# A change to a kernel

A Trainium2 kernel in raw Bass. Each change is traced through the code before it is run; then its result is given, and at the end why.

## The inputs

From the reference program:

~~~python
kernel_name = 'mk_adj_resnorm_d2_adj_r2_8f942a'
_drawn_inputs = setup_inputs
def setup_inputs(seed: int=0):
    np.random.seed(seed)
    _w = jnp.asarray
    def _rec_inputs():
        import jax
        import jax.numpy as jnp
        _gk = jax.random.key(seed)
        x = -0.000929 + 1 * jax.random.normal(jax.random.fold_in(_gk, 1), (8192, 128), jnp.float32)
        _a = jax.random.bernoulli(jax.random.fold_in(_gk, 2), 0.000244141, (8192, 8192))
        _a = jnp.logical_or(_a, jnp.swapaxes(_a, -1, -2))
        _a = jnp.logical_or(_a, jnp.eye(8192, dtype=bool))
        _af = _a.astype(jnp.float32)
        adj = _af
        return (x, adj)
    x, adj = _rec_inputs()
    def _L0_gnn_setup():
        import jax, jax.numpy as jnp
        import numpy as np
        N = 4096
        F_IN = 128
        H = 2
        DH = 64
        NEG = -1000000000.0
        key = jax.random.key(seed)
        k1, k2, k3, k4, k5 = jax.random.split(key, 5)
        node_features = jax.random.normal(k1, (N, F_IN), dtype=jnp.float32)
        adj = (jax.random.uniform(k2, (N, N)) < 32.0 / N).astype(jnp.float32)
        adj = jnp.maximum(adj, jnp.eye(N, dtype=jnp.float32))
        W = jax.random.normal(k3, (H, F_IN, DH), dtype=jnp.float32) * 0.1
        a_self = jax.random.normal(k4, (H, DH), dtype=jnp.float32) * 0.1
        a_neigh = jax.random.normal(k5, (H, DH), dtype=jnp.float32) * 0.1
        bias = jnp.zeros((H * DH,), dtype=jnp.float32)
        return {'node_features': node_features, 'adj_matrix': adj, 'W': W, 'a_self': a_self, 'a_neigh': a_neigh, 'bias': bias}
    _L0_gnn_all = _L0_gnn_setup()
    _L0_gnn_in = {k: v for k, v in _L0_gnn_all.items() if k in ('W', 'a_self', 'a_neigh', 'bias')}
    del _L0_gnn_all
    def _L1_gnn_setup():
        import jax, jax.numpy as jnp
        import numpy as np
        N, D = (4096, 128)
        EDGE_PROB = 0.005
        COS_EPS = 1e-08
        key = jax.random.key(seed)
        kx, ka = jax.random.split(key)
        x = jax.random.normal(kx, (N, D), dtype=jnp.float32)
        adj = (jax.random.uniform(ka, (N, N)) < EDGE_PROB).astype(jnp.float32)
        return {'t': jnp.float32(0.0), 'x': x, 'adj': adj, 'alpha': jnp.float32(0.5), 'beta': jnp.float32(1.0)}
    _L1_gnn_all = _L1_gnn_setup()
    _L1_gnn_in = {k: v for k, v in _L1_gnn_all.items() if k in ('t', 'alpha', 'beta')}
    del _L1_gnn_all
    return {'x': x, 'adj': adj, 'L0_gnn_W': _L0_gnn_in['W'], 'L0_gnn_a_self': _L0_gnn_in['a_self'], 'L0_gnn_a_neigh': _L0_gnn_in['a_neigh'], 'L0_gnn_bias': _L0_gnn_in['bias'], 'L1_gnn_t': _L1_gnn_in['t'], 'L1_gnn_alpha': _L1_gnn_in['alpha'], 'L1_gnn_beta': _L1_gnn_in['beta']}
def setup_inputs(seed=0):
    import zlib
    import numpy as np
    out = dict(_drawn_inputs(seed))
    spreads = {'L0_gnn_bias': (0.0, 0.1)}
    factors = {}
    for name, (base, spread) in spreads.items():
        noise = np.random.default_rng([zlib.crc32(name.encode()), seed]).standard_normal(out[name].shape)
        drawn = base * np.exp(spread * noise) if base else spread * noise
        out[name] = jnp.asarray(drawn.astype(out[name].dtype))
    for name, factor in factors.items():
        out[name] = (out[name] * factor).astype(out[name].dtype)
    return out
~~~

## The kernel

This version passes the check below. Parts that the changes do not touch are left out, as marked.

~~~python
from contextlib import ExitStack
import concourse.bass as bass
from concourse import mybir
from concourse.alu_op_type import AluOpType as ALU
ACT = mybir.ActivationFunctionType
F32 = mybir.dt.float32
F16 = mybir.dt.float16
I32 = mybir.dt.int32
U32 = mybir.dt.uint32
BF16 = mybir.dt.bfloat16
AX_X = mybir.AxisListType.X
RMAX = bass.bass_isa.ReduceOp.max
P = 128
LN_EPS = 1e-5
NORM_FLOOR = 1e-8
SPLIT = 4096.0
def graph_layers_kernel(nc, x, adj, W, a_self, a_neigh, bias, t_in, alpha, beta, out):
    N, D = x.shape
    H, _, DH = W.shape
    NT = N // P
    GB = 4
    GW = GB * P
    NG = N // GW
    CJ = 4
    RING = 4
    CYC = CJ * RING
    TURNS = NT // CYC
    WC = D + H
    VC = 3 * WC + 1
    XC = 2 * D + 2
    DC = 2 * D
    AC = DC + D + 1
# ... lines 33 to 36 left out
    QT = 4
    NQ = NT // QT
    BITS = 16
    WPT = P // BITS
# ... lines 41 to 60 stand in the diff
        def sb(name, shape, dt):
            return ctx.enter_context(nc.sbuf_tensor(name, shape, dt))
        def sem(name):
            return ctx.enter_context(nc.semaphore(name))
        psum = ctx.enter_context(nc.psum_tensor("psum", [P, 8, 512], F32))
        ring = sb("ring", [P, RING, CJ, GW], F32)
        ring_bf = ring[:].bitcast(BF16).rearrange("p r t (w e) -> p r t w e", e=2)
        nodes = sb("nodes", [P, NT, ROW], F32)
        rnorm, dis = nodes[:, :, D], nodes[:, :, D + 1]
        TABLE = NT * (VC + 1) // 2
        arena = sb("arena", [P, TABLE + N], F32)
        V = arena[:, 0:TABLE].bitcast(BF16).rearrange("p (t c) -> p t c", c=VC + 1)
# ... lines 73 to 89 stand in the diff
        w_exp = carve(GB * SLOTS, I32)
        w_top = carve(GB * SLOTS, I32)
        found = carve(GB * LEVELS * SLOTS)
        wide = sb("wide", [P, NT * WC], F32)
        G = wide[:].rearrange("p (t c) -> p t c", c=WC)
# ... lines 95 to 109 stand in the diff
        words = edge
        xT = edge
        ta = sb("ta", [P, GB, D], F32)
        tb = sb("tb", [P, GB, D], F32)
# ... lines 114 to 122 stand in the diff
        ones16 = sb("ones16", [P, P], F16)
        bias_bc = sb("bias_bc", [P, D], F32)
        total_bc = sb("total_bc", [P, D], F32)
        a_bc = bias_bc
        deg = sb("deg", [P, NT], F32)
# ... lines 128 to 136 stand in the diff
        node_q = sb("node_q", [P, GB], F32)
        sm = sb("sm", [P, 40], F32)
        shorts = sm[:, 38:39]
        smax, negmax = sm[:, 0:H], sm[:, 2:2 + H]
        alpha_t, beta_t = sm[:, 4:5], sm[:, 5:6]
        neg_beta, neg_abs, c0 = sm[:, 6:7], sm[:, 7:8], sm[:, 8:9]
        beta_scale, sig, neg_sig, n_c0, sig_s = sm[:, 9:10], sm[:, 10:11], sm[:, 11:12], sm[:, 12:13], sm[:, 13:14]
        mean, ss, var, rstd, nn = (sm[:, 16 + 4 * i:20 + 4 * i] for i in range(5))
# ... lines 145 to 183 left out
        words_ready = sem("words_ready")
        words_free = sem("words_free")
        words_sb = sem("words_sb")
# ... lines 187 to 192 stand in the diff
        unit_f32 = sem("unit_f32")
        unit_ps = sem("unit_ps")
        unit_hi_ready = sem("unit_hi_ready")
# ... lines 196 to 213 left out
        row_free = sem("row_free")
        dis_ready = sem("dis_ready")
# ... lines 216 to 234 stand in the diff
        g_var = sem("g_var")
        g_rstd = sem("g_rstd")
        g_out = sem("g_out")
# ... lines 238 to 243 stand in the diff
            sp.dma_start(Wx[:, 0:D].rearrange("p (h d) -> p h d", h=H),
                         W.rearrange("h f d -> f h d")).then_inc(w_in, 16)
            sp.dma_start(a_bc[:], a_neigh.rearrange("h d -> (h d)").partition_broadcast(P)).then_inc(a_in, 16)
            sp.dma_start(alpha_t, alpha.rearrange("a b -> (a b)").partition_broadcast(P)).then_inc(ab_in, 16)
            sp.dma_start(beta_t, beta.rearrange("a b -> (a b)").partition_broadcast(P)).then_inc(ab_in, 16)
            for k in range(4):
                sp.dma_start(nodes[:, k * (NT // 4):(k + 1) * (NT // 4), 0:D], x_quarters[k]).then_inc(x_in[k], 16)
            sp.wait_ge(wx_ready, 1)
            sp.dma_start(bias_bc[:], bias.partition_broadcast(P)).then_inc(bias_in, 16)
            def load_chunks(layer):
                with sp.Fori(0, NG) as g:
                    with sp.Fori(0, TURNS) as turn:
                        for s in range(RING):
                            sp.wait_ge(chunk_free, layer * NG * TURNS * RING + (g * TURNS + turn) * RING + s + 1)
# ... lines 258 to 271 stand in the diff
        def _(pool):
            pool.memset(mhalf[:], -0.5).then_inc(consts, 1)
            pool.memset(ones16[:], 1.0).then_inc(consts, 1)
# ... lines 275 to 286 left out
            pool.partition_all_reduce(gmax, smax, P, RMAX).then_inc(gmax_ready, 1)
            with pool.Fori(0, NG) as g:
                tiles = bass.ds(g * GB, GB)
                pool.wait_ge(var_ready, g + 1)
                pool.tensor_tensor(rstd, var, mhalf[:, 0:GB], ALU.pow).then_inc(rstd_ready, 1)
                pool.tensor_tensor(dis[:, tiles], deg[:, tiles], mhalf[:, 0:GB], ALU.pow).then_inc(dis_ready, 1)
# ... lines 293 to 301 stand in the diff
                        tiles = bass.ds((q2 * 2 + b) * QT, QT)
                        pool.wait_ge(unit_ps, q2 * 2 + 1)
                        pool.tensor_tensor(unit_f[b], nodes[:, tiles, 0:D],
                                           rnorm[:, tiles].unsqueeze(2).broadcast_to([P, QT, D]),
                                           ALU.mult).then_inc(unit_f32, 1)
                with pool.Fori(0, NG) as g:
                    pool.wait_ge(var_ready, g + NG + 1)
                    pool.tensor_tensor(rstd, var, mhalf[:, 0:GB], ALU.pow).then_inc(rstd_ready, 1)
                    pool.wait_ge(out_ready, g + 1)
                    pool.dma_start(out_groups[g], tb[:]).then_inc(stored, 16)
                    pool.wait_ge(stored, g * 16 + 16)
# ... lines 313 to 349 stand in the diff
            with act.Fori(0, NQ // 2) as q2:
                act.wait_ge(h_ps, q2 * 2 + 1)
                for b in range(2):
                    act.wait_ge(xT_ps, q2 * 2 + b + 1)
                    act.activation(xT[:, b, :], psum[:, b, :], ACT.Copy).then_inc(xT_sb, 1)
            act.wait_ge(scal_ready, 1)
            act.activation(c0, neg_abs, ACT.Exp).then_inc(scal_exp, 1)
# ... lines 357 to 366 left out
            with act.Fori(0, NG) as g:
                tiles = bass.ds(g * GB, GB)
                act.wait_ge(sums_ready, g + 1)
                act.wait_ge(words_used, g + 1)
                for b in range(GB):
                    act.activation(words[:, b, 0:NW], psum[:, GB + b, 0:NW], ACT.Copy).then_inc(words_free, 1)
                act.wait_ge(elu_in, g + 1)
# ... lines 374 to 381 stand in the diff
                               scale=beta_scale).then_inc(score_exp, 1)
            with act.If(dense > 0):
                with act.Fori(0, NQ) as q:
                    tiles = bass.ds(q * QT, QT)
                    act.activation(xsplit[:, tiles, 0:D], nodes[:, tiles, 0:D], ACT.Copy,
                                   scale=SPLIT).then_inc(x1_hi, 1)
                with act.Fori(0, NQ // 2) as q2:
                    for b in range(2):
                        q = q2 * 2 + b
                        act.wait_ge(dx_f32, q + 1)
                        act.activation(dx[:, bass.ds(q * QT, QT), 0:D], dx_f[b][:], ACT.Copy,
                                       scale=SPLIT).then_inc(dx_hi_ready, 1)
                        act.wait_ge(unit_ps, q + 2)
                        act.activation(unit_hi[:, bass.ds(q * QT * P, QT * P)], psum[:, GB + b, :], ACT.Copy,
                                       scale=SPLIT).then_inc(unit_hi_ready, 1)
                exp_scores(0, 0)
                with act.Fori(0, NG) as g:
                    with act.Fori(0, TURNS) as turn:
                        base = act.snap((g * TURNS + turn) * CYC)
                        for k in range(CYC):
                            exp_scores((k + 1) % SB, base + k + 1)
                            act.wait_ge(edge_ready, base + k + 2)
                            act.wait_ge(split_free, base + k + 1)
                            act.activation(edge_hi[:, k % NH, :], edge[:, k % NE, :], ACT.Copy).then_inc(hi_ready, 1)
                    act.wait_ge(diff_summed, g + 2)
# ... lines 407 to 426 stand in the diff
            pe.sem_inc(chunk_free, RING)
# ... lines 428 to 437 stand in the diff
            for q2 in range(NQ // 2):
                pe.wait_ge(x_in[q2 // 2], 16)
                for b in range(2):
                    for t in range(QT):
                        last = nc.tensor.transpose(psum[:, b, t * P:(t + 1) * P], nodes[:, (q2 * 2 + b) * QT + t, 0:D],
                                                   ident[:])
                    last.then_inc(xT_ps, 1)
# ... lines 445 to 457 left out
            def neighbour_sums(g, turn, first):
                pe.wait_ge(table_ready, turn + 1)
                for s in range(RING):
                    pe.wait_ge(chunk_in[s], (g * TURNS + turn + 1) * 16)
                    for b in range(GB):
# ... lines 463 to 465 left out
                        for t in range(CJ):
# ... lines 467 to 469 left out
                            last = nc.tensor.matmul(psum[:, GB + b, bass.ds((turn * CYC + s * CJ + t) * WPT, WPT)],
                                                    adj_ji, bits[:], start=True, stop=True, skip_group_check=True)
                    last.then_inc(chunk_free, 1)
            with pe.Fori(0, NG) as g:
                neighbour_sums(g, 0, True)
                with pe.Fori(1, TURNS) as turn:
                    neighbour_sums(g, turn, False)
                for b in range(GB):
# ... lines 478 to 484 stand in the diff
                sweep(0, D, True)
                with pe.Fori(0, NQ) as q:
# ... lines 487 to 509 left out
                with pe.Fori(0, NG) as g:
# ... lines 511 to 544 left out
                    for b in range(GB):
                        last = sweep(b, AC, False)
                    last.then_inc(acc_ready, 1)
            with pe.Else():
                pe.wait_ge(gather_start, 1)
                sweep(7, D, True)
                with pe.Fori(0, NQ) as q:
                    for t in range(QT):
                        nc.tensor.matmul(psum[:, 7, 0:D], ones32, nodes[:, q * QT + t, 0:D],
# ... lines 554 to 571 stand in the diff
            v = nc.vector
            class Chain:
                def __init__(self, sem):
                    self.sem, self.base, self.n = sem, 0, 0
# ... lines 576 to 586 left out
            def per_tile(ap):
                return ap.unsqueeze(2).broadcast_to([P, GB, D])
            def all_tiles(ap):
                return ap.unsqueeze(1).broadcast_to([P, GB, D])
# ... lines 591 to 635 left out
            def centre(y, link, done):
                link(v.tensor_reduce(mean, y, AX_X, ALU.add))
                link(v.tensor_scalar(mean, mean, -1.0 / D, None, ALU.mult))
                link(v.tensor_tensor(ta[:], y, per_tile(mean), ALU.add))
                link(v.tensor_tensor(tb[:], ta[:], ta[:], ALU.mult))
                link(v.tensor_reduce(ss, tb[:], AX_X, ALU.add))
                v.tensor_scalar(var, ss, 1.0 / D, LN_EPS, ALU.mult, ALU.add).then_inc(done, 1)
# ... lines 643 to 667 left out
            def list_neighbours(g, tiles):
# ... lines 669 to 695 left out
                for b in range(GB):
                    part = found[:, b * LEVELS * SLOTS:(b + 1) * LEVELS * SLOTS]
                    lo, hi = b * SLOTS, b * SLOTS + 8
                    link(v.max(out=key_q[:, lo:lo + 8], in_=part), settle=True)
                    link(v.match_replace(out=part, in_to_replace=key_q[:, lo:lo + 8], in_values=part, imm_value=0.0), settle=True)
# ... lines 701 to 713 stand in the diff
                v.memset(xsplit[:, :, D], 1.0)
                with dve.Fori(0, NQ) as q:
                    tiles = bass.ds(q * QT, QT)
                    dve.wait_ge(x1_hi, q + 1)
                    v.scalar_tensor_tensor(out=xsplit[:, tiles, D + 1:2 * D + 1], in0=nodes[:, tiles, 0:D], scalar=SPLIT,
                                           in1=xsplit[:, tiles, 0:D], op0=ALU.mult,
                                           op1=ALU.subtract).then_inc(x1_lo, 1)
# ... lines 721 to 744 left out
                with dve.Fori(0, NG) as g:
# ... lines 746 to 780 left out
                    link1(v.scalar_tensor_tensor(out=tc[:], in0=nodes[:, tiles, 0:D], scalar=neg_sig, in1=ta[:],
                                                op0=ALU.mult, op1=ALU.add))
                    centre(tc[:], link1, var_ready)
                    dve.wait_ge(rstd_ready, g + NG + 1)
# ... lines 785 to 867 stand in the diff
                quotient_and_norm(g, tiles)
                v.tensor_copy(node_q[:], node_id[:, tiles])
                dve.wait_ge(norm_pow, g + 1)
# ... lines 871 to 897 stand in the diff
                gathered_layer()
            dve.nop()
# ... lines 900 to 918 left out
~~~

## The check

Each version is built for the chip and then run in the instruction-level simulator with its race detector on. The run must end, and the outputs must be finite and agree with the reference within bounds. A version can fail by a data race, a semaphore race, a deadlock, NaN or inf, wrong values, a read of memory that it has not written, or a refusal by the build. The simulator fills memory that was never written with NaN and refuses most reads of bytes that still belong to an earlier tile.

## Change 1, to the kernel above

~~~diff
--- before.py
+++ after.py
@@ -41,20 +41,24 @@
     NW = NT * WPT
     LEVELS = 3
     SLOTS = 16
-    SELF = SLOTS
     ROW = D + 2
-    STEPS = (8, 10, 12, SLOTS)
-    NGB = 2 * QT
-    DQ = 4
+    OWN_ABS, OWN_IS, OWN_LIST = ROW, ROW + 1, ROW + 2 + SLOTS
+    OWN = OWN_LIST + SLOTS
+    LISTED = OWN - ROW
+    THIRDS = 3
+    SIZES = (4, 8, SLOTS)
+    PARTS = 16
     NDQ = 4
     LINKS0 = 52
     LINKS1 = 12
     LINKS_A, LINKS_B = 17, 8
-    assert NW <= 512 and NGB * (NT // NGB) == NT
+    assert NW <= 512 and (NQ - 1) % THIRDS == 0 and N & (N - 1) == 0
     assert D == P and H * DH == D and NG * GW == N and TURNS * CYC == NT and NG % 2 == 0
     adj_chunks = adj.rearrange("(c t p) (g w) -> g c p t w", t=CJ, p=P, w=GW)
     scratch = nc.dram_tensor("scratch_rows", (N, ROW), F32, kind="Internal").ap()
     scratch_groups = scratch.rearrange("(g b p) f -> g p b f", b=GB, p=P)
+    scratch_own = nc.dram_tensor("scratch_own", (N, OWN), F32, kind="Internal").ap()
+    own_groups = scratch_own.rearrange("(g b p) f -> g p b f", b=GB, p=P)
     x_quarters = x.rearrange("(k t p) f -> k p t f", k=4, p=P)
     out_groups = out.rearrange("(g b p) f -> g p b f", b=GB, p=P)
     with ExitStack() as ctx:
@@ -73,17 +77,21 @@
         dx = arena[:, 0:NT * D].bitcast(F16).rearrange("p (t c) -> p t c", c=DC)
         unit_hi = arena[:, TABLE:TABLE + N // 2].bitcast(F16)
         unit_lo = arena[:, TABLE + N // 2:TABLE + N].bitcast(F16)
-        LISTS = NGB * SLOTS * ROW
-        rows = arena[:, 0:LISTS].rearrange("p (b s c) -> p b s c", b=NGB, s=SLOTS)
-        at = [LISTS]
+        QUAD_ROWS = QT * SLOTS * ROW
+        rows = [piece.rearrange("p (b s c) -> p b s c", b=QT, s=SLOTS) for piece in
+                (arena[:, 0:QUAD_ROWS], arena[:, QUAD_ROWS:2 * QUAD_ROWS], nodes[:].rearrange("p t c -> p (t c)"))]
+        at = [2 * QUAD_ROWS]
         def carve(n, dt=F32):
             at[0] += n
-            assert LISTS >= TABLE and at[0] <= TABLE + N
+            assert 2 * QUAD_ROWS >= TABLE and at[0] <= TABLE + N and NT * ROW == QUAD_ROWS
             piece = arena[:, at[0] - n:at[0]]
             return piece if dt == F32 else piece.bitcast(dt)
-        keys = carve(NT * SLOTS).rearrange("p (t s) -> p t s", s=SLOTS)
-        is_slot = carve(NT * (SLOTS + 1)).rearrange("p (t s) -> p t s", s=SLOTS + 1)
-        index = carve(NT * SLOTS, U32).rearrange("p (t s) -> p t s", s=SLOTS)
+        lists = carve(GB * LISTED).rearrange("p (t s) -> p t s", s=LISTED)
+        is_slot = lists[:, :, 2:2 + SLOTS]
+        list_u = lists.bitcast(U32)[:, :, 2 + SLOTS:]
+        order = carve(NT)
+        order_i = carve(NT, I32)
+        node_ix = carve(NT, I32)
         w_val = carve(GB * SLOTS)
         w_at = carve(GB * SLOTS, U32)
         w_base = carve(GB * SLOTS)
@@ -95,15 +103,17 @@
         xsplit = wide[:].bitcast(F16)[:, 0:NT * XC].rearrange("p (t c) -> p t c", c=XC)
         PROD = SLOTS * D
         prod = [wide[:, i * PROD:(i + 1) * PROD].rearrange("p (s d) -> p s d", d=D) for i in range(2)]
-        DIAG = DQ * P
+        DIAG = QT * SLOTS // PARTS * P
         diag = [wide[:, 2 * PROD + i * DIAG:2 * PROD + (i + 1) * DIAG].rearrange("p (s d) -> p s d", d=P)
                 for i in range(NDQ)]
         rest = 2 * PROD + NDQ * DIAG
         SL = QT * (SLOTS + 1)
-        cosine, weight, hop, coef0, coef1 = (wide[:, rest + i * SL:rest + (i + 1) * SL].rearrange(
-            "p (t s) -> p t s", s=SLOTS + 1) for i in range(5))
-        coef = (coef0, coef1)
-        ones32 = wide[:, rest + 5 * SL:rest + 5 * SL + P]
+        cosine, weight, hop, *coef = (wide[:, rest + i * SL:rest + (i + 1) * SL].rearrange(
+            "p (t s) -> p t s", s=SLOTS + 1) for i in range(3 + THIRDS))
+        rest += (3 + THIRDS) * SL
+        ones32 = wide[:, rest:rest + P]
+        own = [ring[:].rearrange("p r t w -> p (r t w)")[:, i * QT * OWN:(i + 1) * QT * OWN].rearrange(
+            "p (t c) -> p t c", c=OWN) for i in range(THIRDS)]
         edge = sb("edge", [P, NE, GW], F32)
         edge_hi = sb("edge_hi", [P, NH, GW], F16)
         edge_lo = sb("edge_lo", [P, NH, GW], F16)
@@ -114,9 +124,11 @@
         tc = sb("tc", [P, GB, D], F32)
         u = sb("u", [P, GB, WC], F32)
         key_q = tc[:, 0, 0:GB * SLOTS]
+        result = [edge[:, i, :].rearrange("p (b d) -> p b d", d=D) for i in range(THIRDS)]
         u_flat = u[:].rearrange("p b c -> p (b c)")
-        index_q = u_flat[:, 0:2 * QT * SLOTS].bitcast(U32).rearrange("p (h c) -> p h c", h=2)
-        quotient = u_flat[:, 2 * QT * SLOTS:2 * QT * SLOTS + 2 * QT].rearrange("p (h c) -> p h c", h=2)
+        own_ix, store_ix = (u_flat[:, i * THIRDS * QT:(i + 1) * THIRDS * QT].bitcast(U32).rearrange(
+            "p (h c) -> p h c", h=THIRDS) for i in range(2))
+        quotient = u_flat[:, 2 * THIRDS * QT:3 * THIRDS * QT].rearrange("p (h c) -> p h c", h=THIRDS)
         ident = sb("ident", [P, P], F32)
         Wx = sb("Wx", [P, WC], F32)
         zeros = sb("zeros", [P, VC + 1], BF16)
@@ -128,9 +140,10 @@
         norm2 = sb("norm2", [P, NT], F32)
         node_id = sb("node_id", [P, NT], F32)
         bits = sb("bits", [P, WPT], BF16)
-        counts = sb("counts", [P, NT + 1], F32)
-        most = sb("most", [P, NT + 1], F32)
-        steps = sb("steps", [P, NT + 1], I32)
+        counts = sb("counts", [P, NT], F32)
+        longest = sb("longest", [P, NQ + 1], F32)
+        most = sb("most", [P, NQ + 1], F32)
+        steps = sb("steps", [P, NQ + 1], I32)
         due = sb("due", [P, NT], F32)
         due_i = sb("due_i", [P, NT], I32)
         degree = sb("degree", [P, NT], F32)
@@ -187,6 +200,7 @@
         words_used = sem("words_used")
         rows_ready = sem("rows_ready")
         rows_stored = sem("rows_stored")
+        lists_ready = sem("lists_ready")
         x1_hi = sem("x1_hi")
         x1_lo = sem("x1_lo")
         all_norms = sem("all_norms")
@@ -216,19 +230,19 @@
         dve_chain = sem("dve_chain")
         dve_chain1 = sem("dve_chain1")
         wait_carrier = sem("wait_carrier")
+        pool_wait_carrier = sem("pool_wait_carrier")
         counted = sem("counted")
         counts_max = sem("counts_max")
         chosen = sem("chosen")
         gather_start = sem("gather_start")
-        gathered = [sem(f"gathered{i}") for i in range(NGB)]
-        index_ready = sem("index_ready")
-        index_used = sem("index_used")
+        gathered = [sem(f"gathered{i}") for i in range(THIRDS)]
+        own_in = [sem(f"own_in{b}") for b in range(QT)]
+        own_ix_ready = sem("own_ix_ready")
         cos_ready = sem("cos_ready")
         cos_exp = sem("cos_exp")
         coef_ready = sem("coef_ready")
         diag_ready = sem("diag_ready")
         diag_used = sem("diag_used")
-        tile_done = sem("tile_done")
         total32_ps = sem("total32_ps")
         total32_read = sem("total32_read")
         near_read = sem("near_read")
@@ -238,6 +252,18 @@
         g_stored = sem("g_stored")
         g_out_free = sem("g_out_free")
         acc = psum[:, 0:GB, :]
+        def by_size(engine, q, quad):
+            taken = engine.value_load(steps[0:1, bass.ds(q, 1)], min_val=1, max_val=SLOTS)
+            def choose(sizes):
+                if len(sizes) == 1:
+                    quad(sizes[0])
+                else:
+                    with engine.If(taken > sizes[0]):
+                        choose(sizes[1:])
+                    with engine.Else():
+                        quad(sizes[0])
+            choose(SIZES)
+            engine.nop()
         block = ctx.enter_context(nc.Block())
         @block.sync
         def _(sp):
@@ -258,14 +284,12 @@
                             sp.dma_start(ring[:, s], adj_chunks[g, turn * RING + s]).then_inc(chunk_in[s], 16)
             load_chunks(0)
             sp.wait_ge(chosen, 1)
-            dense = sp.value_load(steps[0:1, NT:NT + 1], min_val=0, max_val=1)
+            dense = sp.value_load(steps[0:1, NQ:NQ + 1], min_val=0, max_val=1)
             with sp.If(dense > 0):
                 load_chunks(1)
             with sp.Else():
                 with sp.Fori(0, NQ) as q:
-                    sp.wait_ge(g_out, q + 1)
-                    sp.dma_start(out_groups[q], tb[:]).then_inc(g_stored, 16)
-                    sp.wait_ge(g_stored, q * 16 + 16)
+                    sp.wait_ge(g_stored, (q + 1) * QT * 16)
                     sp.sem_inc(g_out_free, 1)
             sp.nop()
         @block.gpsimd
@@ -293,9 +317,10 @@
                 pool.wait_ge(norm_in, g + 1)
                 pool.tensor_tensor(rnorm[:, tiles], norm2[:, tiles], mhalf[:, 0:GB], ALU.pow).then_inc(norm_pow, 1)
             pool.wait_ge(counted, 1)
-            pool.partition_all_reduce(most[:], counts[:], P, RMAX).then_inc(counts_max, 1)
+            pool.partition_all_reduce(most[:], longest[:], P, RMAX).then_inc(counts_max, 1)
+            pool.wait_ge(rows_stored, 3 * 16 * NG + 1)
             pool.wait_ge(chosen, 1)
-            dense = pool.value_load(steps[0:1, NT:NT + 1], min_val=0, max_val=1)
+            dense = pool.value_load(steps[0:1, NQ:NQ + 1], min_val=0, max_val=1)
             with pool.If(dense > 0):
                 with pool.Fori(0, NQ // 2) as q2:
                     for b in range(2):
@@ -313,37 +338,60 @@
                     pool.sem_inc(row_free, 1)
                 pool.wait_ge(stored, 16 * NG)
             with pool.Else():
-                def gather(q, half):
-                    pool.wait_ge(index_ready, q + 1)
+                def gather(q, third):
+                    pool.wait_ge(own_ix_ready, q + 1)
+                    pool.sem_inc(pool_wait_carrier, 1)
                     for b in range(QT):
-                        def take(s):
-                            c = b * SLOTS + s
+                        pool.indirect_dma_start(
+                            own[third][:, b, :], None, scratch_own,
+                            bass.IndirectOffsetOnAxis(ap=own_ix[:, third, b:b + 1], axis=0),
+                            ).then_inc(own_in[b], 16)
+                    def take(s):
+                        for b in range(QT):
+                            if s == 0:
+                                pool.wait_ge(own_in[b], (q + 1) * 16)
+                                pool.sem_inc(pool_wait_carrier, 1)
                             pool.indirect_dma_start(
-                                rows[:, half * QT + b, s, :], None, scratch,
-                                bass.IndirectOffsetOnAxis(ap=index_q[:, half, c:c + 1], axis=0),
-                                bounds_check=N - 1, oob_is_err=False).then_inc(gathered[half * QT + b], 16)
-                        taken = pool.value_load(steps[0:1, bass.ds(q * QT + b, 1)], min_val=STEPS[0], max_val=SLOTS)
-                        for s in range(STEPS[0]):
-                            take(s)
-                        for lo, hi in zip(STEPS, STEPS[1:]):
-                            with pool.If(taken > lo):
-                                for s in range(lo, hi):
-                                    take(s)
-                        pool.nop()
+                                rows[third][:, b, s, :], None, scratch,
+                                bass.IndirectOffsetOnAxis(ap=own[third][:, b, OWN_LIST + s:OWN_LIST + s + 1].bitcast(U32),
+                                                          axis=0),
+                                ).then_inc(gathered[third], 16)
+                    def take_from(s, taken):
+                        take(s)
+                        if s + 1 < SLOTS:
+                            with pool.If(taken > s + 1):
+                                take_from(s + 1, taken)
+                    take_from(0, pool.value_load(steps[0:1, bass.ds(q, 1)], min_val=1, max_val=SLOTS))
+                    pool.nop()
                 def near_pow(q):
                     pool.wait_ge(g_var, q + 1)
                     pool.tensor_tensor(rstd, var, mhalf[:, 0:GB], ALU.pow).then_inc(g_rstd, 1)
-                pool.wait_ge(rows_stored, 16 * NG)
+                def store(q, third):
+                    pool.wait_ge(g_out, q + 1)
+                    pool.sem_inc(pool_wait_carrier, 1)
+                    for b in range(QT):
+                        pool.indirect_dma_start(
+                            out, bass.IndirectOffsetOnAxis(ap=store_ix[:, third, b:b + 1], axis=0),
+                            result[third][:, b, :], None).then_inc(g_stored, 16)
+                def pool_step(q, third):
+                    near_pow(q)
+                    gather(q + THIRDS, third)
+                    store(q, third)
                 pool.wait_ge(gather_start, 1)
                 gather(0, 0)
                 gather(1, 1)
-                with pool.Fori(0, NQ // 2 - 1) as q2:
-                    for half in range(2):
-                        pool.wait_ge(diag_used, (q2 * 2 + half + 1) * QT * SLOTS // DQ + NDQ)
-                        gather(q2 * 2 + half + 2, half)
-                        near_pow(q2 * 2 + half)
-                near_pow(NQ - 2)
-                near_pow(NQ - 1)
+                pool.wait_ge(total32_ps, 1)
+                gather(2, 2)
+                STEADY = (NQ - THIRDS) // THIRDS
+                with pool.Fori(0, STEADY) as q3:
+                    for third in range(THIRDS):
+                        pool_step(q3 * THIRDS + third, third)
+                for q in range(STEADY * THIRDS, NQ):
+                    if q + THIRDS < NQ:
+                        pool_step(q, q % THIRDS)
+                    else:
+                        near_pow(q)
+                        store(q, q % THIRDS)
             pool.nop()
         @block.scalar
         def _(act):
@@ -374,8 +422,11 @@
                 act.activation(tb[:], tb[:], ACT.Exp).then_inc(elu_exp, 1)
                 act.wait_ge(rows_ready, g + 1)
                 act.dma_start(scratch_groups[g], nodes[:, tiles, :]).then_inc(rows_stored, 16)
+                act.dma_start(own_groups[g][:, :, 0:ROW], nodes[:, tiles, :]).then_inc(rows_stored, 16)
+                act.wait_ge(lists_ready, g + 1)
+                act.dma_start(own_groups[g][:, :, ROW:OWN], lists).then_inc(rows_stored, 16)
             act.wait_ge(chosen, 1)
-            dense = act.value_load(steps[0:1, NT:NT + 1], min_val=0, max_val=1)
+            dense = act.value_load(steps[0:1, NQ:NQ + 1], min_val=0, max_val=1)
             def exp_scores(bank, n):
                 act.wait_ge(score_ps, n + 1)
                 act.activation(psum[:, GB + bank, :], psum[:, GB + bank, :], ACT.Exp, bias=neg_abs,
@@ -407,20 +458,22 @@
                     act.wait_ge(u_free, g + 1)
                     act.activation(u[:, :, 0:D + 1], acc[:, :, DC:AC], ACT.Copy).then_inc(att_copied, 1)
             with act.Else():
-                def near_weights(q, half):
+                def near_weights(q, third, size):
                     act.wait_ge(cos_ready, q + 1)
-                    act.activation(weight, cosine, ACT.Exp, bias=neg_abs, scale=beta_t).then_inc(cos_exp, 1)
+                    act.activation(weight[:, :, 0:size + 1], cosine[:, :, 0:size + 1], ACT.Exp, bias=neg_abs,
+                                   scale=beta_t).then_inc(cos_exp, 1)
                     act.wait_ge(coef_ready, q + 1)
-                    for d in range(QT * SLOTS // DQ):
-                        act.wait_ge(diag_used, q * (QT * SLOTS // DQ) + d + 1)
-                        b, s = divmod(d * DQ, SLOTS)
-                        for k in range(DQ):
+                    for d in range(PARTS):
+                        act.wait_ge(diag_used, q * PARTS + d + 1)
+                        for k in range(QT * size // PARTS):
+                            b, s = divmod(d * (QT * size // PARTS) + k, size)
                             last = act.activation(diag[d % NDQ][:, k, :], ident[:], ACT.Copy,
-                                                  scale=coef[half][:, b, s + k:s + k + 1])
+                                                  scale=coef[third][:, b, 1 + s:2 + s])
                         last.then_inc(diag_ready, 1)
-                with act.Fori(0, NQ // 2) as q2:
-                    for half in range(2):
-                        near_weights(q2 * 2 + half, half)
+                with act.Fori(0, NQ // THIRDS) as q3:
+                    for third in range(THIRDS):
+                        by_size(act, q3 * THIRDS + third, lambda size: near_weights(q3 * THIRDS + third, third, size))
+                by_size(act, NQ - 1, lambda size: near_weights(NQ - 1, 0, size))
             act.nop()
         @block.tensor
         def _(pe):
@@ -428,10 +481,12 @@
             pe.sem_inc(sums_free, GB)
             pe.sem_inc(words_free, GB)
             pe.sem_inc(diag_used, NDQ)
-            pe.sem_inc(near_read, 2)
+            pe.sem_inc(near_read, THIRDS)
+            pe.sem_inc(g_out_free, THIRDS)
+            pe.sem_inc(rows_stored, 1)
             pe.sem_inc(split_free, NH)
             for start in (h_ps, unit_ps, unit_ready, dx_ready, diff_summed, att_copied, edge_ready, lo_ready, row_free,
-                          words_used, g_out_free):
+                          words_used):
                 pe.sem_inc(start, 1)
             pe.wait_ge(consts, 6 + BITS)
             pe.wait_ge(wx_ready, 1)
@@ -478,7 +533,7 @@
                     last = sweep(b, VC, False)
                 last.then_inc(sums_ready, 1)
             pe.wait_ge(chosen, 1)
-            dense = pe.value_load(steps[0:1, NT:NT + 1], min_val=0, max_val=1)
+            dense = pe.value_load(steps[0:1, NQ:NQ + 1], min_val=0, max_val=1)
             with pe.If(dense > 0):
                 pe.wait_ge(x1_lo, NG)
                 pe.wait_ge(sums_free, NG * GB + GB)
@@ -554,18 +609,19 @@
                                          start=False, stop=False, skip_group_check=True)
                 sweep(7, D, False).then_inc(total32_ps, 1)
                 pe.wait_ge(total32_read, 1)
-                with pe.Fori(0, NQ // 2) as q2:
-                    for half in range(2):
-                        q = q2 * 2 + half
-                        pe.wait_ge(near_read, q + 1)
-                        for d in range(QT * SLOTS // DQ):
-                            b, s = divmod(d * DQ, SLOTS)
-                            pe.wait_ge(diag_ready, q * (QT * SLOTS // DQ) + d + 1)
-                            for k in range(DQ):
-                                last = nc.tensor.matmul(psum[:, half * QT + b, 0:D], diag[d % NDQ][:, k, :],
-                                                        rows[:, half * QT + b, s + k, 0:D],
-                                                        start=s + k == 0, stop=s + k == SLOTS - 1)
-                            last.then_inc(diag_used, 1)
+                def near_sums(q, third, size):
+                    pe.wait_ge(near_read, q + 1)
+                    for d in range(PARTS):
+                        pe.wait_ge(diag_ready, q * PARTS + d + 1)
+                        for k in range(QT * size // PARTS):
+                            b, s = divmod(d * (QT * size // PARTS) + k, size)
+                            last = nc.tensor.matmul(psum[:, third, b * D:(b + 1) * D], diag[d % NDQ][:, k, :],
+                                                    rows[third][:, b, s, 0:D], start=s == 0, stop=s == size - 1)
+                        last.then_inc(diag_used, 1)
+                with pe.Fori(0, NQ // THIRDS) as q3:
+                    for third in range(THIRDS):
+                        by_size(pe, q3 * THIRDS + third, lambda size: near_sums(q3 * THIRDS + third, third, size))
+                by_size(pe, NQ - 1, lambda size: near_sums(NQ - 1, 0, size))
             pe.nop()
         @block.vector
         def _(dve):
@@ -701,13 +757,16 @@
                     ins = v.max(out=key_q[:, hi:hi + 8], in_=part)
                 link(ins)
                 kq = key_q.rearrange("p (b s) -> p b s", s=SLOTS)
-                link(v.tensor_scalar(is_slot[:, tiles, 0:SLOTS], kq, 0.0, None, ALU.is_gt))
-                v.tensor_reduce(counts[:, tiles], is_slot[:, tiles, 0:SLOTS], AX_X, ALU.add)
+                dve.wait_ge(rows_stored, g * 3 * 16 + 1)
+                v.tensor_tensor(lists[:, :, 0], norm2[:, tiles], rnorm[:, tiles], ALU.mult)
+                link(v.tensor_scalar(is_slot, kq, 0.0, None, ALU.is_gt))
+                v.tensor_reduce(counts[:, tiles], is_slot, AX_X, ALU.add)
                 ids = node_q[:].unsqueeze(2).broadcast_to([P, GB, SLOTS])
                 wb = w_base.rearrange("p (b s) -> p b s", s=SLOTS)
-                link(v.tensor_tensor(wb, is_slot[:, tiles, 0:SLOTS], ids, ALU.mult))
+                link(v.tensor_tensor(wb, is_slot, ids, ALU.mult))
                 link(v.tensor_tensor(wb, ids, wb, ALU.subtract))
-                v.scalar_tensor_tensor(out=index[:, tiles, :], in0=wb, scalar=-1.0, in1=kq, op0=ALU.add, op1=ALU.add)
+                v.scalar_tensor_tensor(out=list_u, in0=wb, scalar=-1.0, in1=kq, op0=ALU.add,
+                                       op1=ALU.add).then_inc(lists_ready, 1)
             def counts_deg(tiles):
                 return degree[:, tiles]
             def dense_layer():
@@ -785,83 +844,84 @@
                     v.tensor_tensor(tb[:], ta[:], per_tile(rstd), ALU.mult).then_inc(out_ready, 1)
                     assert link1.n == LINKS1, link1.n
             def gathered_layer():
-                v.memset(rows[:, :, STEPS[0]:, :], 0.0)
-                v.memset(ones32, 1.0).then_inc(gather_start, 1)
                 near = Chain(dve_chain1)
-                def next_index(q, half):
-                    v.tensor_copy(index_q[:, half, :].rearrange("p (b s) -> p b s", s=SLOTS),
-                                  index[:, bass.ds(q * QT, QT), :]).then_inc(index_ready, 1)
-                def coefficients(q, half, base):
+                def next_own(q, third):
+                    v.tensor_copy(own_ix[:, third, :], node_ix[:, bass.ds(q * QT, QT)].bitcast(U32)).then_inc(own_ix_ready, 1)
+                def coefficients(q, third, base, size):
                     near.start(base)
-                    tiles = bass.ds(q * QT, QT)
-                    bufs = slice(half * QT, (half + 1) * QT)
-                    c17 = coef[half]
+                    near_rows, mine, all_slots = rows[third], own[third], slice(0, size + 1)
                     for b in range(QT):
-                        reach = dve.value_load(due_i[0:1, bass.ds(q * QT + b, 1)], min_val=16 * STEPS[0],
-                                               max_val=16 * SLOTS * NT // NGB)
-                        dve.wait_ge(gathered[half * QT + b], reach)
-                        near(v.tensor_tensor(prod[b % 2], rows[:, half * QT + b, :, 0:D],
-                                             nodes[:, q * QT + b, 0:D].unsqueeze(1).broadcast_to([P, SLOTS, D]),
-                                             ALU.mult))
-                        ins = v.tensor_reduce(cosine[:, b, 0:SLOTS], prod[b % 2], AX_X, ALU.add)
+                        near(v.tensor_tensor(prod[b % 2][:, 0:size, :], near_rows[:, b, 0:size, 0:D],
+                                             mine[:, b, 0:D].unsqueeze(1).broadcast_to([P, size, D]), ALU.mult))
+                        ins = v.tensor_reduce(cosine[:, b, 1:size + 1], prod[b % 2][:, 0:size, :], AX_X, ALU.add)
                     near(ins)
-                    near(v.tensor_tensor(cosine[:, :, 0:SLOTS], cosine[:, :, 0:SLOTS], rows[:, bufs, :, D], ALU.mult))
-                    near(v.tensor_tensor(cosine[:, :, SELF], norm2[:, tiles], rnorm[:, tiles], ALU.mult))
-                    v.tensor_tensor(cosine, cosine, per_slot(rnorm[:, tiles]), ALU.mult).then_inc(cos_ready, 1)
-                    near(v.tensor_tensor(hop[:, :, 0:SLOTS], rows[:, bufs, :, D + 1], is_slot[:, tiles, 0:SLOTS],
+                    def per_slot(ap):
+                        return ap.unsqueeze(2).broadcast_to([P, QT, size + 1])
+                    near(v.tensor_tensor(cosine[:, :, 1:size + 1], cosine[:, :, 1:size + 1], near_rows[:, :, 0:size, D],
                                          ALU.mult))
-                    near(v.tensor_scalar(hop[:, :, SELF], dis[:, tiles], 1.0, None, ALU.mult))
-                    near(v.tensor_tensor(hop, hop, per_slot(dis[:, tiles]), ALU.mult))
+                    near(v.tensor_scalar(cosine[:, :, 0], mine[:, :, OWN_ABS], 1.0, None, ALU.mult))
+                    v.tensor_tensor(cosine[:, :, all_slots], cosine[:, :, all_slots], per_slot(mine[:, :, D]),
+                                    ALU.mult).then_inc(cos_ready, 1)
+                    taken = mine[:, :, OWN_IS:OWN_IS + size + 1]
+                    near(v.tensor_tensor(hop[:, :, 1:size + 1], near_rows[:, :, 0:size, D + 1], taken[:, :, 1:size + 1],
+                                         ALU.mult))
+                    near(v.tensor_scalar(hop[:, :, 0], mine[:, :, D + 1], 1.0, None, ALU.mult))
+                    near(v.tensor_tensor(hop[:, :, all_slots], hop[:, :, all_slots], per_slot(mine[:, :, D + 1]),
+                                         ALU.mult))
                     dve.wait_ge(cos_exp, q + 1)
-                    near(v.scalar_tensor_tensor(out=weight, in0=weight, scalar=c0, in1=is_slot[:, tiles, :],
-                                                op0=ALU.subtract, op1=ALU.mult))
-                    share = quotient[:, half, :]
-                    near(v.tensor_reduce(share, weight, AX_X, ALU.add))
+                    w = weight[:, :, all_slots]
+                    near(v.scalar_tensor_tensor(out=w, in0=w, scalar=c0, in1=taken, op0=ALU.subtract, op1=ALU.mult))
+                    share = quotient[:, third, :]
+                    near(v.tensor_reduce(share, w, AX_X, ALU.add))
                     near(v.tensor_scalar(share, share, n_c0, None, ALU.add))
                     near(v.reciprocal(share, share))
                     near(v.tensor_scalar(share, share, sig, None, ALU.mult))
-                    near(v.tensor_tensor(weight, weight, per_slot(share), ALU.mult))
-                    near(v.tensor_tensor(c17, weight, hop, ALU.add))
-                    v.tensor_scalar(c17[:, :, SELF], c17[:, :, SELF], sig, None, ALU.subtract).then_inc(coef_ready, 1)
+                    near(v.tensor_tensor(w, w, per_slot(share), ALU.mult))
+                    near(v.tensor_tensor(coef[third][:, :, all_slots], w, hop[:, :, all_slots], ALU.add))
+                    v.tensor_scalar(coef[third][:, :, 0], coef[third][:, :, 0], sig, None,
+                                    ALU.subtract).then_inc(coef_ready, 1)
                     assert near.n == LINKS_A, near.n
-                def finish(q, half, base):
+                def weigh(q, third, base):
+                    reach = dve.value_load(due_i[0:1, bass.ds(q, 1)], min_val=16 * QT,
+                                           max_val=16 * QT * SLOTS * (NQ // THIRDS + 1))
+                    def quad(size):
+                        dve.wait_ge(gathered[third], reach)
+                        coefficients(q, third, base, size)
+                    by_size(dve, q, quad)
+                def finish(q, third, base):
                     near.start(base)
-                    tiles = bass.ds(q * QT, QT)
+                    dve.wait_ge(coef_ready, q + 1)
+                    near(v.tensor_tensor(ta[:], own[third][:, :, 0:D], per_tile(coef[third][:, :, 0]), ALU.mult))
+                    near(v.tensor_tensor(tb[:], all_tiles(total_bc[:]), per_tile(quotient[:, third, :]), ALU.mult))
+                    near(v.tensor_tensor(ta[:], ta[:], tb[:], ALU.add))
+                    dve.wait_ge(diag_used, q * PARTS + PARTS + NDQ)
+                    sums = psum[:, third, :].rearrange("p (b d) -> p b d", d=D)
+                    v.tensor_tensor(tc[:], ta[:], sums, ALU.add).then_inc(near_read, 1)
+                    dve.wait_ge(near_read, q + THIRDS + 1)
+                    centre(tc[:], near, g_var)
                     dve.wait_ge(g_out_free, q + 1)
-                    near(v.tensor_tensor(ta[:], nodes[:, tiles, 0:D], per_tile(coef[half][:, :, SELF]), ALU.mult))
-                    near(v.tensor_tensor(tb[:], all_tiles(total_bc[:]), per_tile(quotient[:, half, :]), ALU.mult))
-                    near(v.tensor_tensor(ta[:], ta[:], tb[:], ALU.add))
-                    dve.wait_ge(diag_used, q * (QT * SLOTS // DQ) + QT * SLOTS // DQ + NDQ)
-                    v.tensor_tensor(tc[:], ta[:], psum[:, half * QT:(half + 1) * QT, 0:D], ALU.add)\
-                     .then_inc(near_read, 1)
-                    dve.wait_ge(near_read, q + 3)
-                    centre(tc[:], near, g_var)
+                    v.tensor_copy(store_ix[:, third, :], node_ix[:, bass.ds(q * QT, QT)].bitcast(U32))
                     dve.wait_ge(g_rstd, q + 1)
-                    v.tensor_tensor(tb[:], ta[:], per_tile(rstd), ALU.mult).then_inc(g_out, 1)
+                    v.tensor_tensor(result[third], ta[:], per_tile(rstd), ALU.mult).then_inc(g_out, 1)
                     assert near.n == LINKS_B, near.n
-                def per_slot(ap):
-                    return ap.unsqueeze(2).broadcast_to([P, QT, SLOTS + 1])
-                next_index(0, 0)
-                next_index(1, 1)
+                v.memset(ones32, 1.0).then_inc(gather_start, 1)
+                for q in range(THIRDS):
+                    next_own(q, q)
                 dve.wait_ge(total32_ps, 1)
                 v.tensor_scalar(total_bc[:], psum[:, 7, 0:D], c0, None, ALU.mult).then_inc(total32_read, 1)
                 dve.wait_ge(total32_read, 1)
                 LINKS_AB = LINKS_A + LINKS_B
-                coefficients(0, 0, 0)
-                next_index(2, 0)
-                with dve.Fori(0, NQ // 2 - 1) as q2:
-                    for half in range(2):
-                        q = q2 * 2 + half
+                weigh(0, 0, 0)
+                with dve.Fori(0, NQ // THIRDS) as q3:
+                    for third in range(THIRDS):
+                        q = q3 * THIRDS + third
                         base = dve.snap(q * LINKS_AB + LINKS_A)
-                        coefficients(q + 1, 1 - half, base)
-                        next_index((q + 3) % NQ, 1 - half)
-                        finish(q, half, base + LINKS_A)
-                base = (NQ - 2) * LINKS_AB + LINKS_A
-                coefficients(NQ - 1, 1, base)
-                finish(NQ - 2, 0, base + LINKS_A)
-                finish(NQ - 1, 1, base + LINKS_AB)
+                        next_own((q + THIRDS) % NQ, third)
+                        weigh(q + 1, (third + 1) % THIRDS, base)
+                        finish(q, third, base + LINKS_A)
+                finish(NQ - 1, 0, (NQ - 1) * LINKS_AB + LINKS_A)
             dve.wait_ge(bias_in, 16)
-            v.memset(is_slot[:, :, SELF], 1.0)
+            v.memset(lists[:, :, 1], 1.0)
             with dve.Fori(0, NG) as g:
                 tiles = bass.ds(g * GB, GB)
                 link.start(dve.snap(g * LINKS0 + FIRST))
@@ -871,27 +931,41 @@
                 dve.wait_ge(dis_ready, g + 1)
                 v.tensor_scalar(rnorm[:, tiles], rnorm[:, tiles], 1.0 / NORM_FLOOR, None,
                                 ALU.min).then_inc(rows_ready, 1)
+                dve.wait_ge(rows_ready, g + 1)
                 list_neighbours(g, tiles)
                 assert link.n == LINKS0, link.n
             link.start(NG * LINKS0 + FIRST)
-            link(v.scalar_tensor_tensor(out=due[:], in0=counts[:, 0:NT], scalar=1.0, in1=degree[:], op0=ALU.add,
+            link(v.scalar_tensor_tensor(out=due[:], in0=counts[:], scalar=1.0, in1=degree[:], op0=ALU.add,
                                         op1=ALU.not_equal))
-            v.tensor_reduce(counts[:, NT:NT + 1], due[:], AX_X, ALU.max).then_inc(counted, 1)
+            v.tensor_reduce(longest[:, NQ:NQ + 1], due[:], AX_X, ALU.max)
+            link(v.scalar_tensor_tensor(out=counts[:], in0=counts[:], scalar=float(N), in1=node_id[:], op0=ALU.mult,
+                                        op1=ALU.add))
+            for k in range(0, NT, 8):
+                link(v.max(out=order[:, k:k + 8], in_=counts[:]))
+                if k + 8 < NT:
+                    link(v.match_replace(out=counts[:], in_to_replace=order[:, k:k + 8], in_values=counts[:],
+                                         imm_value=0.0))
+            link(v.tensor_scalar(order_i, order, -1.0, None, ALU.add))
+            v.tensor_scalar(node_ix, order_i, N - 1, None, ALU.bitwise_and)
+            link(v.tensor_scalar(order_i, order_i, N.bit_length() - 1, None, ALU.logical_shift_right))
+            v.tensor_copy(longest[:, 0:NQ], order_i.rearrange("p (q t) -> p q t", t=QT)[:, :, 0]).then_inc(counted, 1)
             dve.wait_ge(counts_max, 1)
-            slots, flag = most[:, 0:NT], steps[:, NT:NT + 1]
-            link(v.tensor_scalar(due[:], slots, float(STEPS[0]), float(STEPS[1] - STEPS[0]), ALU.is_gt, ALU.mult))
-            link(v.tensor_scalar(due[:], due[:], float(STEPS[0]), None, ALU.add))
-            for lo, hi, more in zip(STEPS[1:], STEPS[2:], (counts, degree)):
-                link(v.tensor_scalar(more[:, 0:NT], slots, float(lo), float(hi - lo), ALU.is_gt, ALU.mult))
-                link(v.tensor_tensor(due[:], due[:], more[:, 0:NT], ALU.add))
-            v.tensor_copy(steps[:, 0:NT], due[:])
-            v.tensor_copy(flag, most[:, NT:NT + 1])
-            link(v.tensor_scalar(due[:], due[:], 16.0, None, ALU.mult))
-            for t in range(NGB, NT, NGB):
-                link(v.tensor_tensor(due[:, t:t + NGB], due[:, t:t + NGB], due[:, t - NGB:t], ALU.add))
+            link(v.tensor_scalar(due[:, 0:NQ], most[:, 0:NQ], 1.0, None, ALU.max))
+            first = due[:, 0:THIRDS]
+            link(v.memset(first, float(SIZES[0])))
+            for small, large in zip(SIZES, SIZES[1:]):
+                link(v.tensor_scalar(longest[:, 0:THIRDS], most[:, 0:THIRDS], float(small), float(large - small),
+                                     ALU.is_gt, ALU.mult))
+                link(v.tensor_tensor(first, first, longest[:, 0:THIRDS], ALU.add))
+            v.tensor_copy(steps[:, 0:NQ], due[:, 0:NQ])
+            v.tensor_copy(steps[:, NQ:NQ + 1], most[:, NQ:NQ + 1])
+            link(v.tensor_scalar(due[:, 0:NQ], due[:, 0:NQ], 16.0 * QT, None, ALU.mult))
+            for q in range(THIRDS, NQ, THIRDS):
+                end = min(q + THIRDS, NQ)
+                link(v.tensor_tensor(due[:, q:end], due[:, q:end], due[:, q - THIRDS:end - THIRDS], ALU.add))
             v.tensor_copy(due_i[:], due[:]).then_inc(chosen, 1)
             dve.wait_ge(chosen, 1)
-            dense = dve.value_load(steps[0:1, NT:NT + 1], min_val=0, max_val=1)
+            dense = dve.value_load(steps[0:1, NQ:NQ + 1], min_val=0, max_val=1)
             with dve.If(dense > 0):
                 dense_layer()
             with dve.Else():
~~~

### Trace

1. The diff, hunk by hunk.
- Constants: `THIRDS = 3`, `SIZES`, `PARTS = 16`, `OWN`; new DRAM `scratch_own`.
- Arena: `rows` becomes three buffers, the third being `nodes`; `lists`, `order`, `order_i` and `node_ix` are carved.
- `wide`: `coef` and `ones32` are re-laid; `own` lies in `ring`, `result` in `edge`, `own_ix`, `store_ix` and `quotient` in `u`.
- `counts`, `most` and `steps` are resized and `longest` is new; semaphores `lists_ready`, `own_in`, `own_ix_ready` and `pool_wait_carrier` are new; `by_size` is new.
- SP: counts `g_stored`, no longer stores.
- Pool: gathers own rows, then neighbours, near powers, scatters.
- ACT: three DMAs per group on `rows_stored`; sized diagonals.
- PE: start credits, `near_sums` in banks 0 to 2.
- DVE: `lists` reused per group, a per-partition sort, sized coefficients, `finish`.

2. Sizes. N = 8192, D = 128, NT = 64, NG = NQ = 16, ROW = 130, OWN = 164, LISTED = 34. `QUAD_ROWS` = 4·16·130 = 8320 = NT·ROW. TABLE = 64·392/2 = 12544 ≤ 16640. The carves add 136 + 3·64 + 5·64 + 192 = 840, ending at 17480 ≤ 20736. `wide`: 4096 + 2048 + 408 + 128 = 6680 ≤ 8320. `own` takes 1968 of 8192 ring words. `u` uses 36 of 520. All the asserts hold.

3. Columns. `lists` holds the norm at 0, self at 1, `is_slot` at 2 to 17, indices at 18 to 33. In `own` these are 130, 131, 132 and 148, matching `OWN_ABS`, `OWN_IS` and `OWN_LIST`. Index bits travel by DMA and are bitcast back to U32. Closed.

4. Sort. `counts * N + node_id` stays near 16·8192 + 8192, exact in fp32. The list formula `ids - ids*is - 1 + kq` gives the own index for an empty slot, so `node_id` is one-based; subtracting 1, masking with N − 1 and shifting by 13 recover node and count. Eight rounds of `v.max` with `match_replace` order all 64 columns, descending. `longest` takes the head of each quad. Closed.

5. Are unfilled slots ever read as garbage? Quads 0 to 2 gather 4, 8 or 16 slots, their full size. Later quads have smaller maxima, so size(q) never exceeds what that buffer's first quad wrote. Stale rows are finite and multiplied by a zero `taken`. `due` is 64 per step, summed in strides of 3, and each `take` makes four increments of 16. Closed.

6. Chains. `coefficients` links 4 products, the last reduce, then 12 more: 17. `finish` links 3 + 5 = 8. Both equal their constants, in every size branch.

7. PE and ACT for size 4: 16 parts of one matrix; size 16: 16 parts of four. `divmod` covers every (b, s) in order. Groups of one bank run one after another, so a later `start` clearing the bank's bits does not hurt a finished group. `near_read` starts at 3; PE at q = 3 waits for 4, one read of bank 0. `diag_used` starts at 4, and DVE waits q·16 + 20. Closed.

8. Reuse of the gather buffers. `gather(q+3)` follows `near_pow(q)`, which waits for `g_var` q + 1; `finish(q)` signals that after waiting for all of q's `diag_used` and reading `own`. `gather(2, 2)` overwrites `nodes`: Pool has waited `rows_stored` ≥ 769 = 48·16 + 1, all of it, and `total32_ps`. Iteration q of DVE supplies `own_ix` for q + 3 before `weigh(q+1)`, so no cycle appears: at q = 0 Pool needs `own_ix_ready` 4, given by `next_own(3, 0)`; at q = 12 it gathers 15; 13 to 15 only finish. `own_in[b]` has one DMA outstanding per semaphore. Closed.

9. `rows_stored` while the groups run. DVE, before overwriting the single `lists` buffer, executes `dve.wait_ge(rows_stored, g * 3 * 16 + 1)`. The increments are PE's 1 and, per group, three ACT DMAs of 16: two after `rows_ready` g + 1 and one after `lists_ready` g + 1. For g = 0 the credit of 1 is PE's own start increment, and earlier PE work already precedes DVE. For g = 1 the wait is 49, meant to say that group 0's three DMAs have ended.

10. Can group 1's DMAs fill that count? DVE increments `rows_ready` to 2 in group 1 before it calls `list_neighbours(1)`, where the wait sits. ACT, after issuing group 0's `lists` DMA, does group 1's copies and exponentials, passes `rows_ready` ≥ 2 and issues two DMAs on the same semaphore. No printed ACT line waits for `rows_stored`. So 1 + 32 from group 0 plus 16 of the 32 from group 1 make 49 while group 0's third DMA, the one that reads `lists`, is unfinished.

11. Does the shared ACT queue order them? The Trainium skill's DMA page states that completion is not FIFO per issuing engine, and that two DMAs in flight sharing one semaphore can let the wait pass on the later one's increments. It asks for one semaphore per in-flight slot. The wait at g = 1 can therefore be met by different increments, and `lists` is then written with its DMA read unordered. The work of a whole group stands between, so values would most likely be right in simulated time; the order is still unproven. The same holds for g = 2 to 15.

12. `g_stored`. SP waits `(q + 1) * QT * 16`; in the last steps, which have no gather, `store(q+1)` follows `near_pow(q+1)` and `g_out`, neither of which waits for `store(q)` to land, because `g_out_free` begins with three credits. Four later scatters can thus contribute to the count for q in those steps: a second instance of the same fault, guarding `result` and `store_ix`. It is met after the one in step 10.

13. Weighing. Sizes, counts, sort and gather protocol close; no deadlock and no wrong value were found. The open fault is the partial wait on `rows_stored` at g = 1, repeated in `g_stored`. If the simulator takes one queue's DMAs as completing in order, both would go unreported and the version would pass. By the stated ordering rules, the forecast is a semaphore race, first met at DVE's wait for 49.

Verdict before the run: it fails with a semaphore race (chance of passing: 36 in 100).

### Result

The version failed with a semaphore race.

~~~text
SemaphoreRace: DVE (I-7659) waits for semaphore $145 rows_stored >= 49, which can be met by Activation (I-2644) (incremented it to 17), Activation (I-2649) (incremented it to 33), Activation (I-2655) (incremented it to 49) and also by Activation (I-2655) (incremented it to 49), Activation (I-2644) (incremented it to 65), Activation (I-2649) (incremented it to 81): on hardware the wait may pass after either.
~~~

## Trying a fix

Step 10 found it: the alternative sets in the message are group 0's three DMAs, I-2644, I-2649 and I-2655, against I-2655 with group 1's first two, for DVE's 49. The `lists` DMA needs its own count; step 12's `g_stored` needs one per third.

~~~diff
--- before.py
+++ after.py
@@ -202,4 +202,5 @@
         rows_stored = sem("rows_stored")
         lists_ready = sem("lists_ready")
+        lists_stored = sem("lists_stored")
         x1_hi = sem("x1_hi")
         x1_lo = sem("x1_lo")
@@ -250,5 +251,5 @@
         g_rstd = sem("g_rstd")
         g_out = sem("g_out")
-        g_stored = sem("g_stored")
+        g_stored = [sem(f"g_stored{i}") for i in range(THIRDS)]
         g_out_free = sem("g_out_free")
         acc = psum[:, 0:GB, :]
@@ -289,7 +290,10 @@
                 load_chunks(1)
             with sp.Else():
-                with sp.Fori(0, NQ) as q:
-                    sp.wait_ge(g_stored, (q + 1) * QT * 16)
-                    sp.sem_inc(g_out_free, 1)
+                with sp.Fori(0, NQ // THIRDS) as q3:
+                    for third in range(THIRDS):
+                        sp.wait_ge(g_stored[third], (q3 + 1) * QT * 16)
+                        sp.sem_inc(g_out_free, 1)
+                sp.wait_ge(g_stored[0], (NQ // THIRDS + 1) * QT * 16)
+                sp.sem_inc(g_out_free, 1)
             sp.nop()
         @block.gpsimd
@@ -319,5 +323,6 @@
             pool.wait_ge(counted, 1)
             pool.partition_all_reduce(most[:], longest[:], P, RMAX).then_inc(counts_max, 1)
-            pool.wait_ge(rows_stored, 3 * 16 * NG + 1)
+            pool.wait_ge(rows_stored, 2 * 16 * NG)
+            pool.wait_ge(lists_stored, 16 * NG + 1)
             pool.wait_ge(chosen, 1)
             dense = pool.value_load(steps[0:1, NQ:NQ + 1], min_val=0, max_val=1)
@@ -373,5 +378,5 @@
                         pool.indirect_dma_start(
                             out, bass.IndirectOffsetOnAxis(ap=store_ix[:, third, b:b + 1], axis=0),
-                            result[third][:, b, :], None).then_inc(g_stored, 16)
+                            result[third][:, b, :], None).then_inc(g_stored[third], 16)
                 def pool_step(q, third):
                     near_pow(q)
@@ -425,5 +430,5 @@
                 act.dma_start(own_groups[g][:, :, 0:ROW], nodes[:, tiles, :]).then_inc(rows_stored, 16)
                 act.wait_ge(lists_ready, g + 1)
-                act.dma_start(own_groups[g][:, :, ROW:OWN], lists).then_inc(rows_stored, 16)
+                act.dma_start(own_groups[g][:, :, ROW:OWN], lists).then_inc(lists_stored, 16)
             act.wait_ge(chosen, 1)
             dense = act.value_load(steps[0:1, NQ:NQ + 1], min_val=0, max_val=1)
@@ -484,5 +489,5 @@
             pe.sem_inc(near_read, THIRDS)
             pe.sem_inc(g_out_free, THIRDS)
-            pe.sem_inc(rows_stored, 1)
+            pe.sem_inc(lists_stored, 1)
             pe.sem_inc(split_free, NH)
             for start in (h_ps, unit_ps, unit_ready, dx_ready, diff_summed, att_copied, edge_ready, lo_ready, row_free,
@@ -758,5 +763,5 @@
                 link(ins)
                 kq = key_q.rearrange("p (b s) -> p b s", s=SLOTS)
-                dve.wait_ge(rows_stored, g * 3 * 16 + 1)
+                dve.wait_ge(lists_stored, g * 16 + 1)
                 v.tensor_tensor(lists[:, :, 0], norm2[:, tiles], rnorm[:, tiles], ALU.mult)
                 link(v.tensor_scalar(is_slot, kq, 0.0, None, ALU.is_gt))
~~~

The next `lists` DMA needs `lists_ready`, given after DVE's wait, so no later increment can fill that count. Store q + 3 needs `g_out` q + 4, given after SP's release of q, so each third's count is closed too. Third 0 gets six stores, matching the final wait for 384. Three more semaphores are taken. The chief risk is another fault in the gathered branch, in left-out code or in a reuse of aliased memory, that the first race hid. Chance of passing: 72 in 100.

The patched version failed with a data race.

~~~text
RaceCondition: Single-core race (core 0)
WRITE(ta) without proper synchronization with prior op READ(ta) which is DVE instruction #1944, but this WRITE is only synchronized with DVE instructions through #1942.
Prior Instruction I-9287 : DVE TensorTensor wait:S[g_rstd]>=R[DVE_tmp_8289] out=[dt.float32@edge_set+1024:[[2048, 128], [1, 512]]] in=[dt.float32@ta_set:[[512, 128], [1, 512]], dt.float32@sm_set+28:[[40, 128], [1, 4], [0, 128]]] op=AluOpType.mult  update:S[g_out]++1
Current Instruction I-9291 : DVE TensorTensor wait:S[coef_ready]>=16 out=[dt.float32@ta_set:[[512, 128], [1, 512]]] in=[dt.float32@ring_set:[[8192, 128], [164, 4], [1, 128]], dt.float32@wide_set+6348:[[8320, 128], [17, 4], [0, 128]]] op=AluOpType.mult  update:S[dve_chain1]++1
~~~

### A second try, on top of the first

The run reports neither `rows_stored` nor `g_stored`: the first fault is gone and one it hid now shows. I-9291 waits for `coef_ready` 16, so it is the first product of `finish(15)`, writing `ta`. I-9287 writes `result[2]` and increments `g_out`: the last product of `finish(14)`, still reading `ta`. Inside the loop `weigh` stands between two `finish` calls, and its chained waits order that read. The last `finish` follows directly, and `coef_ready` reached 16 in `weigh(15)`, before I-9287. Change 1 set this off when it moved the `g_out_free` wait from the head of `finish` to after `centre` and gave it three credits. The tail must wait for `g_out` 15. Only this call lacks an intervening `weigh`.

~~~diff
--- before.py
+++ after.py
@@ -925,4 +925,5 @@
                         weigh(q + 1, (third + 1) % THIRDS, base)
                         finish(q, third, base + LINKS_A)
+                dve.wait_ge(g_out, NQ - 1)
                 finish(NQ - 1, 0, (NQ - 1) * LINKS_AB + LINKS_A)
             dve.wait_ge(bias_in, 16)
~~~

`g_out` reaches 15 exactly when I-9287 completes, and its sixteenth increment is ordered after the new wait, so the read of `ta` is closed without a semaphore race or deadlock. No chain count changes. The reported race stands in the last quad, so little remains unseen, among it its normalisation, its scatter, SP's last wait and the comparison of values. Wrong values or an unordered access in that tail are the remaining risk. Chance of passing: 87 in 100.

The patched version passed the check.

The run confirms both repairs together; no run tested the `g_stored` split alone, and the patched version was not run on a chip. The patch cures the faults that the check reports: each guarded reuse waits for its own completions. That a chip could meet the second one is not shown. VectorE's queue is strict FIFO, so a later write overtaking an earlier read of `ta` is doubtful, and the added wait may do no more than give the check its proof. The second try's sentence that the chained waits of `weigh` order that read rests on the body of `Chain`, which is left out; no run reported a race there. It gives up no part of change 1, only the freedom of the last `finish` to start before `g_out` 15. The race reported in the gathered branch shows that this branch ran; its runs say nothing of the dense one.

## Why change 1 failed

The deciding rule is the Trainium skill's DMA page: completion is not FIFO per issuing engine, and DMAs in flight on one semaphore can fill each other's count. Before the change no buffer reused per group was read by a DMA on `rows_stored`: `is_slot` and `index` had space for all tiles, and the printed wait, Pool's, was for the total. `g_stored` had one store out at a time. A chip could be harmed too, since `lists` may be overwritten while its DMA still reads it; likely rare, not run.

The second fault has another rule: the check takes an earlier read by VectorE as finished for a later VectorE write only when a wait or an explicit drain covers its completion, and a wait on an older count of that engine does not. Before the change `g_out_free` had one credit, so its wait at the head of `finish` followed SP's wait for the previous store, and that store followed `g_out`.

The trace in hindsight. Steps 9 to 11 decided the verdict: the wait for 49 can also be met with group 1's DMAs. The message's second set, 1 + 16 + 32, includes group 0's `lists` DMA; step 10's set, 1 + 32 + 16, leaves it out. Taken as whole DMAs, neither set frees `lists` early on a chip, since on each DMA engine a group 1 increment comes after that engine's read of `lists` for group 0. What endangers `lists` is a count filled unevenly: some engines add group 1's increments while another has not yet read its share of `lists`. Step 12 undercounts: "Four later scatters can thus contribute". With three credits in `g_out_free` and no gather between the last stores, stores q + 1 and q + 2 can both be out there, eight scatters. No run reported that second instance; it was mended from the code in the first try. The trace missed the race on `ta`: step 6 counted the links of `finish`, and step 8 followed the gather buffers, but neither looked at two `finish` calls in a row. Step 9's "earlier PE work already precedes DVE" rested on no quoted line, and step 11's "values would most likely be right" is a guess, not run. The sizes, chain counts and gather counts recount correctly, and the patched version, which keeps them, passed.

To carry over. When several DMAs share one completion semaphore, of one buffer or of many, check whether one that a wait does not count can increment it without being ordered after that wait or after the increments that it counts. If so, split the semaphore or hold the later DMA back, so that each wait covers all the DMAs that can be out on its semaphore. When a wait is moved or given more credits, check also what else it ordered, above all in the loop's tail.
